# A change to a kernel

A Trainium2 kernel in raw Bass. Each change is traced through the code before it is run; then its result is given, and at the end why.

## The inputs

From the reference program:

~~~python
kernel_name = 'mk_adaln_ffn_d1_seqx_r4_5651e8'
_drawn_inputs = setup_inputs
def setup_inputs(seed: int=0):
    np.random.seed(seed)
    _w = jnp.asarray
    def _rec_inputs():
        import jax
        import jax.numpy as jnp
        _rk = jax.random.key(seed)
        x = 7.22e-05 + 1 * jax.random.normal(jax.random.fold_in(_rk, 1), (8, 512, 256), jnp.float32)
        _lenS = 512 - jax.random.randint(jax.random.fold_in(_rk, 7), (8,), 0, max(1, 512 // 4) + 1, jnp.int32)
        _lenS2 = 512 - jax.random.randint(jax.random.fold_in(_rk, 8), (8,), 0, max(1, 512 // 4) + 1, jnp.int32)
        cond_2048 = 0.997298 + 0.498944 * jax.random.normal(jax.random.fold_in(_rk, 11), (8, 512), jnp.float32)
        return (x, cond_2048)
    x, cond_2048 = _rec_inputs()
    def _L0_cond_setup():
        import jax, jax.numpy as jnp
        import numpy as np
        EPS_IN = 1e-05
        EPS_DM = 1e-08
        def _dcoef(weight, style):
            return jax.lax.rsqrt(jnp.einsum('oi,bi->bo', jnp.square(weight), jnp.square(style)) + EPS_DM)
        key = jax.random.key(seed)
        ks = jax.random.split(key, 7)
        B, S, H = (8, 256, 256)
        lim = 1.0 / np.sqrt(H)
        u = lambda k, shp: jax.random.uniform(k, shp, jnp.float32, -lim, lim)
        return {'x': jax.random.normal(ks[0], (B, S, H), jnp.float32), 'q_weight': u(ks[1], (H, H)), 'k_weight': u(ks[2], (H, H)), 'v_weight': u(ks[3], (H, H)), 'w_weight': u(ks[4], (H, H)), 'u_weight': u(ks[5], (H, H)), 'styles': jax.random.normal(ks[6], (B, 2 * H), jnp.float32) * 0.5 + 1.0, 'num_heads': 16}
    _L0_cond_all = _L0_cond_setup()
    _L0_cond_in = {k: v for k, v in _L0_cond_all.items() if k in ('q_weight', 'k_weight', 'v_weight', 'w_weight', 'u_weight')}
    del _L0_cond_all
    def _L0_ffn_setup():
        import jax, jax.numpy as jnp
        import numpy as np
        INT8_MAX = 127.0
        def _absmax_scale(x, axes):
            amax = jnp.max(jnp.abs(x), axis=axes, keepdims=True)
            return jnp.maximum(amax, 1e-12) / INT8_MAX
        key = jax.random.key(seed)
        k1, k2 = jax.random.split(key)
        lhs = jax.random.normal(k1, (4, 2048, 256), dtype=jnp.float32)
        rhs = jax.random.normal(k2, (256, 256), dtype=jnp.float32)
        return {'lhs': lhs, 'rhs': rhs}
    _L0_ffn_all = _L0_ffn_setup()
    _L0_ffn_in = {k: v for k, v in _L0_ffn_all.items() if k in ('rhs',)}
    del _L0_ffn_all
    return {'x': x, 'cond_2048': cond_2048, 'L0_cond_q_weight': _L0_cond_in['q_weight'], 'L0_cond_k_weight': _L0_cond_in['k_weight'], 'L0_cond_v_weight': _L0_cond_in['v_weight'], 'L0_cond_w_weight': _L0_cond_in['w_weight'], 'L0_cond_u_weight': _L0_cond_in['u_weight'], 'L0_ffn_rhs': _L0_ffn_in['rhs']}
def setup_inputs(seed=0):
    import zlib
    import numpy as np
    out = dict(_drawn_inputs(seed))
    spreads = {}
    factors = {}
    for name, (base, spread) in spreads.items():
        noise = np.random.default_rng([zlib.crc32(name.encode()), seed]).standard_normal(out[name].shape)
        drawn = base * np.exp(spread * noise) if base else spread * noise
        out[name] = jnp.asarray(drawn.astype(out[name].dtype))
    for name, factor in factors.items():
        out[name] = (out[name] * factor).astype(out[name].dtype)
    return out
~~~

## The kernel

This version passes the check below. Parts that the changes do not touch are left out, as marked.

~~~python
from contextlib import ExitStack
import concourse.bass as bass
from concourse import mybir
F32 = mybir.dt.float32
F32R = mybir.dt.float32r
BF16 = mybir.dt.bfloat16
I32 = mybir.dt.int32
ALU = mybir.AluOpType
ACT = mybir.ActivationFunctionType
AX = mybir.AxisListType
P = 128
INT8_MAX = 127.0
MAGIC = 1.5 * 2.0 ** 23
EPS_NORM, EPS_DEMOD, EPS_AMAX = 1e-5, 1e-8, 1e-12
SAFE_SCORE = 60.0
Q_PARTS = (0, 0, 1)
K_PARTS = (0, 1, 0)
PART_PRODUCTS = ((0, 0), (0, 1), (1, 0))
WQ, WK, WV, WW, WU = range(5)
class Tally:
    def __init__(self):
        self.count = 0
# ... lines 23 to 32 left out
                [("v", a, 0), ("rhs", 0, 2)]]
    if t == last:
        return [[("v", t, 1), ("v", t, 2)],
                [("v", t, 3), ("yqt", y, 1)],
                [("y", z, 0), ("ffn", y, 0), ("ffn", y, 1)],
                [("y", z, 1)],
                [("yqt", z, 0)],
                [("yqt", z, 1)],
                [("ffn", z, 0), ("ffn", z, 1)],
                [("y", t, 0), ("y", t, 1)]]
    ffn = [[("ffn", y, n)] if y >= 0 else [] for n in range(2)]
    return [[("v", t, 1), ("v", t, 2)],
            [("v", t, 3), ("xt", a, 0), ("xt", a, 1)] + ([("yqt", y, 1)] if y >= 0 else []),
            [("y", z, 0)] + ffn[0],
            [("q", a, 0), ("k", a, 0)],
            [("q", a, 1), ("k", a, 1)],
            [("y", z, 1), ("norms", a, 0)],
            ffn[1] + [("fold", a, 0)],
            [("v", a, 0), ("yqt", z, 0)]]
def adaln_ffn_kernel(nc, x, cond, wq, wk, wv, ww, wu, rhs, out):
    B, S, H = x.shape
    NH, D = 16, H // 16
    KT = S // P
    HC = H // P
    G = NH // 4
    HG = P // D
    NB = len(Q_PARTS)
    BIAS = NB * D
    ROWS = BIAS + 2
    HALF = P // 2
    NP = NH // 2
    GP = NP // HC
    DV = 32
    ROUNDS = G * KT
    UNITS = 2 * ROUNDS
    SUPER = ROUNDS // 2
    RING = 3
    NW = 3
    M_USES = NH * KT + 1
    STACK = 2 * 2 * NB * 16
    SHIFT = 2 * 2 * 16
    ORDER = [("cond", 0, 0), ("sums", 0, 0), ("xt", 0, 0), ("xt", 0, 1), ("sums", 0, 1), ("norms", 0, 0), ("fold", 0, 0),
             ("rows", 0, 0), ("rows", 0, 1)]
    PROLOGUE_USES = len(ORDER)
    for t in range(B):
        for fill in step_fills(t, B - 1):
            ORDER += fill
    USE = {key: n for n, key in enumerate(ORDER)}
    assert len(USE) == len(ORDER)
    zero_dram = nc.dram_tensor("zero_dram", (2, NP, S), F32).ap()
    rows_dram = nc.dram_tensor("rows_dram", (B, 3, H), F32).ap()
    ctx = ExitStack()
    with ctx:
        def sb(name, shape, dt=F32):
            return ctx.enter_context(nc.sbuf_tensor(name, shape, dt))
        def sem(name):
            return ctx.enter_context(nc.semaphore(name))
        ident = sb("ident", [P, P])
        ones = sb("ones", [P, P])
        head_ones = sb("head_ones", [P, 32], BF16)
        half = sb("half", [P, 1])
        wv_nat = sb("wv_nat", [P, HC, H])
        ww_t = sb("ww_t", [P, HC, H])
        wu_t = sb("wu_t", [P, HC, H])
        table = sb("table", [P, 1])
        first_batch = sb("first_batch", [B, P])
        qk_w = sb("qk_w", [P, 2, 2, HC, H], F32R)
        vs_w = sb("vs_w", [P, 2, HC, 2 * H], F32R)
        rhs_q = sb("rhs_q", [P, HC, H], BF16)
        rhs_amax = sb("rhs_amax", [P, HC])
        rhs_scale = sb("rhs_scale", [P, HC])
        rhs_inv = sb("rhs_inv", [P, HC])
        rhs_scale_row = sb("rhs_scale_row", [P, H])
        cond_t = sb("cond_t", [P, 2 * HC, B])
        cond_sq = sb("cond_sq", [P, 2 * HC, B])
        demod = sb("demod", [P, 5 * HC, B])
        demod_sum = sb("demod_sum", [P, 5 * HC, B])
        demod_t = sb("demod_t", [P, 5 * HC, B])
        cols = sb("cols", [P, B, 4])
        x_sb = sb("x_sb", [P, KT, H])
        rows = sb("rows", [P, 4, H])
        stats = sb("stats", [P, KT, 6])
        mv = sb("mv", [P, KT, 2])
        var_eps = sb("var_eps", [P, KT])
        rstd = sb("rstd", [P, KT])
        x_t = sb("x_t", [P, 2, HC, S], F32R)
        parts = sb("parts", [P, 4, 2, S], F32R)
        squares = sb("squares", [P, 4, S], BF16)
        norm_max = sb("norm_max", [P, 1])
# ... lines 122 to 133 left out
        probs = sb("probs", [P, RING, 4, S])
        in_half = sb("in_half", [P, 2])
        o_raw = sb("o_raw", [P, S])
        den = sb("den", [P, S])
        den_t = sb("den_t", [P, S])
        inv_den = sb("inv_den", [P, S // DV, 2])
        inv_t = den_t
        HALF_S = S // 2
        o_n = sb("o_n", [P, 2, S])
        probs_flat = probs[:, :, :, :].rearrange("p r j t -> p (r j t)")
        w_sq = probs_flat[:, 0:5 * HC * H].rearrange("p (m c i) -> p m c i", m=5, c=HC)
        zero_rows = probs_flat[0:2 * NP, 5 * HC * H:5 * HC * H + S]
        cond_nat = probs_flat[0:B, 5 * HC * H + S:5 * HC * H + S + 2 * H]
        y_q = sb("y_q", [P, KT, H])
        x_res = sb("x_res", [P, KT, H])
        res = sb("res", [P, KT, H])
        amax = sb("amax", [P, KT])
        y_scale = sb("y_scale", [P, 2, KT])
        y_inv = sb("y_inv", [P, KT])
        demod_rows = o_n[:, :, :].rearrange("p k h -> p (k h)")[0:B, 0:3 * H].rearrange(
            "b (m o) -> b m o", m=3)
        y_qt = sb("y_qt", [P, HC, S], BF16)
        y_int = sb("y_int", [P, KT, H], BF16)
        ident_b = sb("ident_b", [P, P], BF16)
        by_two = [y_q[:, :, :].rearrange("p (m c) i -> p m c i", m=2),
                  x_res[:, :, :].rearrange("p (m c) i -> p m c i", m=2)]
        w_nat = [by_two[0][:, 0, :, :], by_two[0][:, 1, :, :], wv_nat[:, :, :], by_two[1][:, 0, :, :], by_two[1][:, 1, :, :]]
        rhs_nat = res[:, 0:HC, :]
        rhs_t = skip[:, 1, 0:HC, :]
        rhs_diag = skip[:, 1, HC, :].rearrange("p (c o) -> p c o", c=HC)
        scores = ctx.enter_context(nc.psum_tensor("scores", [P, 4, S], F32))
        o_acc = ctx.enter_context(nc.psum_tensor("o_acc", [P, S], F32))
        work = ctx.enter_context(nc.psum_tensor("work", [P, NW, S], F32))
        def first_bank(m):
            return scores[:, m, :] if m < 4 else o_acc[:, :]
        w_loaded = [sem(f"w_loaded{m}") for m in range(5)]
        rhs_loaded, cond_loaded = sem("rhs_loaded"), sem("cond_loaded")
        first_x = [sem(f"first_x{i}") for i in range(2)]
        rows_stored, rows_loaded, style_loaded = sem("rows_stored"), sem("rows_loaded"), sem("style_loaded")
        x_loaded, res_loaded, pool_stored = sem("x_loaded"), sem("res_loaded"), sem("pool_stored")
        stack_loaded = [sem(f"stack_loaded{g}") for g in range(HC)]
        shift_loaded = sem("shift_loaded")
        zero_loaded = [sem(f"zero_loaded{par}") for par in range(2)]
        pool_setup, const_ready = sem("pool_setup"), sem("const_ready")
        k_cleared = sem("k_cleared")
        q_cleared = [sem(f"q_cleared{par}") for par in range(2)]
        demod_summed, root_ready, demod_ready = sem("demod_summed"), sem("root_ready"), sem("demod_ready")
        weight_ready, w_sq_ready, rhs_ready = sem("weight_ready"), sem("w_sq_ready"), sem("rhs_ready")
        first_rows = sem("first_rows")
        cond_ready, split_hi, split_done = sem("cond_ready"), sem("split_hi"), sem("split_done")
        first_ready, first_hi, wu_ready, ww_ready = sem("first_ready"), sem("first_hi"), sem("wu_ready"), sem("ww_ready")
        cols_ready, demod_rows_ready = sem("cols_ready"), sem("demod_rows_ready")
        work_ready, work_freed = sem("work_ready"), sem("work_freed")
        wvs_ready, wd_ready = sem("wvs_ready"), sem("wd_ready")
        var_ready, rstd_ready, xn_ready, xt_ready = sem("var_ready"), sem("rstd_ready"), sem("xn_ready"), sem("xt_ready")
        hi_ready, low_ready, zero_stored = sem("hi_ready"), sem("low_ready"), sem("zero_stored")
        squares_ready, norms_summed, norms_ready = sem("squares_ready"), sem("norms_summed"), sem("norms_ready")
        flag_ready, fold_ready, v_ready = sem("flag_ready"), sem("fold_ready"), sem("v_ready")
        m_ready, m_freed = sem("m_ready"), sem("m_freed")
        shift_ready, last_stored = sem("shift_ready"), sem("last_stored")
        inverse_ready, demod_step = sem("inverse_ready"), sem("demod_step")
        st_ready, exp_done, pv_done, o_saved = sem("st_ready"), sem("exp_done"), sem("pv_done"), sem("o_saved")
        den_ready = sem("den_ready")
        o_normed, yq_ready, yqt_ready = sem("o_normed"), sem("yq_ready"), sem("yqt_ready")
        last_normed = sem("last_normed")
        res_ready, res_added = sem("res_ready"), sem("res_added")
        last_added, integers_t, product_t = sem("last_added"), sem("integers_t"), sem("product_t")
        dve_step = sem("dve_step")
        unit_ready, half_ready = sem("unit_ready"), sem("half_ready")
        spare = sem("spare")
        block = ctx.enter_context(nc.Block())
        @block.sync
        def _(sp):
            def load_x(a):
                sp.dma_start(x_sb[:, :, :], x[a].rearrange("(k p) h -> p k h", p=P)).then_inc(x_loaded, 16)
                sp.dma_start(rows[:, 0, :], cond[a, 0:H].partition_broadcast(P)).then_inc(style_loaded, 16)
            def load_rows(a):
                sp.dma_start(rows[:, 1:4, :], rows_dram[a].partition_broadcast(P)).then_inc(rows_loaded, 16)
            def load_residual(z):
                sp.dma_start(x_res[:, :, :], x[z].rearrange("(k p) h -> p k h", p=P)).then_inc(res_loaded, 16)
            def wait(semaphore, value):
                sp.wait_ge(semaphore, value)
                sp.sem_inc(spare, 1)
            def zero_shift(par):
                for e in range(2):
                    sp.dma_start(q_stack[e * HALF + BIAS:e * HALF + ROWS, par, :, :].bitcast(F32), zero_dram[:, :, :]
                                 ).then_inc(zero_loaded[par], 16)
            def load_stack(a, n, part):
                g, is_k = n // 2, n % 2
                stack, which = (k_stack, K_PARTS) if is_k else (q_stack, Q_PARTS)
                wait((hi_ready, low_ready)[part], a * 4 + (n + 1))
                for j in range(NB):
                    if which[j] == part:
                        for e in range(2):
                            rows_of = slice(e * HALF + j * D, e * HALF + (j + 1) * D)
                            sp.dma_start(stack[rows_of, a % 2, g * GP:(g + 1) * GP, :].bitcast(F32),
                                         parts[e * HALF:(e + 1) * HALF, n, part, :].bitcast(F32)
                                         ).then_inc(stack_loaded[g], 16)
            def load_shift(a):
                wait(flag_ready, a + 1)
                small = sp.value_load(flag[0:1, 0:1], min_val=0, max_val=1)
                with sp.If(small == 1):
                    sp.sem_inc(shift_loaded, SHIFT)
                with sp.Else():
                    if a >= 2:
                        wait(zero_loaded[a % 2], a // 2 * 32)
                    wait(shift_ready, a + 1)
                    for j in range(2):
                        for e in range(2):
                            row = e * HALF + BIAS + j
                            sp.dma_start(q_stack[row:row + 1, a % 2, :, :].bitcast(F32),
                                         shift[e * NP:(e + 1) * NP, j, :].bitcast(F32)).then_inc(shift_loaded, 16)
                sp.nop()
            first = x[0].rearrange("(k p) h -> p k h", p=P)
            sp.dma_start(x_sb[:, 0:2, :], first[:, 0:2, :]).then_inc(first_x[0], 16)
            sp.dma_start(rows[:, 0, :], cond[0, 0:H].partition_broadcast(P)).then_inc(style_loaded, 16)
            sp.dma_start(x_sb[:, 2:4, :], first[:, 2:4, :]).then_inc(first_x[1], 16)
            sp.wait_ge(w_loaded[WK], 16)
            sp.wait_ge(first_x[0], 16)
            for m, w in ((WV, wv), (WW, ww), (WU, wu)):
                sp.dma_start(w_nat[m], w.rearrange("(c p) i -> p c i", p=P)).then_inc(w_loaded[m], 16)
            sp.dma_start(rhs_nat, rhs.rearrange("(c p) o -> p c o", p=P)).then_inc(rhs_loaded, 16)
            sp.wait_ge(xt_ready, 2)
            load_x(1)
            sp.wait_ge(q_cleared[0], 1)
            load_stack(0, 0, 0)
            load_stack(0, 0, 1)
            sp.wait_ge(k_cleared, 1)
            load_stack(0, 1, 1)
            load_stack(0, 2, 0)
            load_stack(0, 2, 1)
            load_stack(0, 3, 1)
            load_shift(0)
            sp.wait_ge(demod_rows_ready, 1)
            sp.dma_start(rows_dram[:, :, :], demod_rows[:, :, :]).then_inc(rows_stored, 16)
            sp.wait_ge(q_cleared[1], 1)
            sp.wait_ge(k_cleared, 2)
            sp.wait_ge(zero_stored, 16)
            for t in range(B):
                a, y = t + 1, t - 2
                if 2 <= a < B:
                    wait(exp_done, t * UNITS)
                    zero_shift(a % 2)
                if y >= 0:
                    wait(res_added, 2 * y)
                    load_residual(y)
                if a < B:
                    if t == 0:
                        wait(rows_stored, 16)
                    wait(v_ready, a * KT)
                    wait(wd_ready, a)
                    load_rows(a)
                    if a + 1 < B:
                        wait(work_ready, USE[("xt", a, 1)] + 1)
                        load_x(a + 1)
                    for n in range(4):
                        for part in range(2):
                            load_stack(a, n, part)
                    load_shift(a)
            for z in (B - 2, B - 1):
                wait(res_added, 2 * z)
                load_residual(z)
            for i in range(2):
                if i == 0:
                    sp.wait_ge(res_added, 2 * (B - 1) + 1)
                else:
                    sp.wait_ge(last_added, 1)
                sp.dma_start(out[B - 1, 2 * i * P:2 * (i + 1) * P, :].rearrange("(k p) h -> p k h", p=P),
                             res[:, 2 * i:2 * i + 2, :]).then_inc(last_stored, 16)
            sp.wait_ge(last_stored, 32)
            sp.wait_ge(pool_stored, 16 * (B - 1))
        @block.gpsimd
        def _(pool):
            nc.gpsimd.memset(ident[:, :], 0.0).then_inc(pool_setup, 1)
            pool.wait_ge(pool_setup, 1)
            nc.gpsimd.affine_select(out=ident[:, :], in_=ident[:, :], compare_op=ALU.not_equal, fill=1.0, base=0,
                                    pattern=[[-1, P]], channel_multiplier=1).then_inc(const_ready, 1)
            nc.gpsimd.memset(half[:, :], -0.5).then_inc(pool_setup, 1)
            nc.gpsimd.memset(ones[:, :], 1.0).then_inc(const_ready, 1)
            nc.gpsimd.memset(zero_rows, 0.0).then_inc(pool_setup, 1)
            pool.wait_ge(const_ready, 1)
            nc.gpsimd.tensor_copy(ident_b[:, :], ident[:, :]).then_inc(unit_ready, 1)
            nc.gpsimd.memset(first_batch[:, :], 0.0).then_inc(pool_setup, 1)
            pool.wait_ge(pool_setup, 4)
            nc.gpsimd.memset(first_batch[0:1, :], 1.0).then_inc(pool_setup, 1)
            nc.gpsimd.memset(k_stack[:, 0, :, :].bitcast(F32), 1.0).then_inc(k_cleared, 1)
            pool.wait_ge(pool_setup, 5)
            nc.gpsimd.dma_start(zero_dram.rearrange("j h t -> (j h) t"), zero_rows).then_inc(zero_stored, 16)
            nc.gpsimd.memset(v_aug[:, :, :, :], 1.0).then_inc(pool_setup, 1)
            pool.wait_ge(pool_setup, 6)
            def inverse_root(a):
                pool.wait_ge(var_ready, a + 1)
                nc.gpsimd.tensor_tensor(rstd[:, :], var_eps[:, :], half[:, :].broadcast_to([P, KT]), ALU.pow
                                        ).then_inc(rstd_ready, 1)
            def demodulation():
                some = slice(2 * HC, 5 * HC)
                root, square = demod[:, some, :], demod_t[:, some, :]
# ... lines 331 to 345 left out
            def scale_values(a):
                for c in range(HC):
                    last = nc.gpsimd.tensor_scalar(wv_scaled[:, c, :], wv_nat[:, c, :], cols[:, a, 2 + c:3 + c],
                                                   None, ALU.mult)
                last.then_inc(wvs_ready, 1)
            def demodulate_output(b):
                if b == 0:
                    pool.wait_ge(first_rows, 1)
                else:
                    pool.wait_ge(rows_loaded, b * 16)
                for c in range(HC):
                    last = nc.gpsimd.tensor_tensor(w_demod[:, b % 2, c, :], ww_t[:, c, :], rows[:, 2, :], ALU.mult)
                last.then_inc(wd_ready, 1)
            def square(a, n):
                pool.wait_ge(hi_ready, a * 4 + (n + 1))
                nc.gpsimd.tensor_tensor(squares[:, n, :], parts[:, n, 0, :], parts[:, n, 0, :], ALU.mult
                                        ).then_inc(squares_ready, 1)
            def add_residual(z):
                pool.wait_ge(res_loaded, z * 16 + 16)
                for i in range(1 if z == B - 1 else 2):
                    two = slice(2 * i, 2 * i + 2)
                    pool.wait_ge(res_ready, z * 2 + (i + 1))
                    nc.gpsimd.tensor_tensor(res[:, two, :], res[:, two, :], x_res[:, two, :], ALU.add
                                            ).then_inc(res_added, 1)
            def store(z):
                pool.wait_ge(res_added, z * 2 + 2)
                pool.sem_inc(spare, 1)
                nc.gpsimd.dma_start(out[z].rearrange("(k p) h -> p k h", p=P), res[:, :, :]).then_inc(pool_stored, 16)
# ... lines 374 to 403 left out
        def _(act):
            act.dma_start(cond_nat, cond[:, :]).then_inc(cond_loaded, 16)
            for m, w in ((WQ, wq), (WK, wk)):
                act.dma_start(w_nat[m], w.rearrange("(c p) i -> p c i", p=P)).then_inc(w_loaded[m], 16)
            act.wait_ge(const_ready, 2)
            nc.scalar.activation(table[:, :], ones[:, 0:1], ACT.Sqrt)
            def squared(m):
                act.wait_ge(weight_ready, m + 1)
                nc.scalar.activation(w_sq[:, m, :, :], first_bank(m).rearrange("p (c o) -> p c o", c=HC), ACT.Square
                                     ).then_inc(w_sq_ready, 1)
            def rounded(m, dst, done):
                nc.scalar.activation(dst, first_bank(m).rearrange("p (c o) -> p c o", c=HC), ACT.Copy).then_inc(done, 1)
            def roots(chunks, done):
                act.wait_ge(demod_summed, done)
                nc.scalar.activation(demod[:, chunks, :], demod_sum[:, chunks, :], ACT.Sqrt).then_inc(root_ready, 1)
            def first_features(c):
                use = USE[("xt", 0, c)]
                act.wait_ge(work_ready, use + 1)
                nc.scalar.activation(x_t[:, 0, c, :], work[:, use % NW, :], ACT.Copy).then_inc(first_hi, 1)
            squared(WQ)
            squared(WK)
            rounded(WQ, qk_w[:, 0, WQ, :, :], split_hi)
            rounded(WK, qk_w[:, 0, WK, :, :], split_hi)
            roots(slice(0, 2 * HC), 1)
            squared(WV)
            squared(WW)
            squared(WU)
            rounded(WV, vs_w[:, 0, :, 0:H], split_hi)
            first_features(0)
            first_features(1)
            rounded(WU, wu_t[:, :, :], wu_ready)
            rounded(WW, ww_t[:, :, :], ww_ready)
            def high_part(a, n):
                if a == 0:
                    bank = scores[:, n, :]
                    act.wait_ge(first_ready, n + 1)
                    if n == 0:
                        act.wait_ge(cols_ready, 1)
                else:
                    use = USE[("k" if n % 2 else "q", a, n // 2)]
                    bank = work[:, use % NW, :]
                    act.wait_ge(work_ready, use + 1)
                    act.wait_ge(stack_loaded[n // 2], a * STACK)
                scale = cols[:, a, n // 2:n // 2 + 1] if n % 2 == 0 else 1.0
                nc.scalar.activation(parts[:, n, 0, :], bank, ACT.Copy, scale=scale).then_inc(hi_ready, 1)
            def load_first_keys(n, j):
                for e in range(2):
                    rows_of = slice(e * HALF + j * D, e * HALF + (j + 1) * D)
                    act.dma_start(k_stack[rows_of, 0, n // 2 * GP:(n // 2 + 1) * GP, :].bitcast(F32),
                                  parts[e * HALF:(e + 1) * HALF, n, 0, :].bitcast(F32)).then_inc(stack_loaded[n // 2], 16)
            def exponentials(r):
                for u in (2 * r, 2 * r + 1):
                    act.wait_ge(st_ready, u + 1)
                    if u % 2 == 0 and r >= RING:
                        act.wait_ge(pv_done, r - RING + 1)
                    pair = 2 * (u % 2)
                    nc.scalar.activation(probs[:, r % RING, pair:pair + 2, :], scores[:, pair:pair + 2, :],
                                         ACT.Exp).then_inc(exp_done, 1)
            def save_first(pair):
                act.wait_ge(pv_done, KT * (2 * pair + 1))
                if pair > 0:
                    act.wait_ge(o_normed, pair)
                nc.scalar.activation(o_raw[:, :], o_acc[:, :], ACT.Copy, scale=in_half[:, 0:1])
                nc.scalar.activation(den[:, :], o_acc[:, :], ACT.Copy, scale=in_half[:, 1:2]).then_inc(o_saved, 1)
            high_part(0, 0)
            high_part(0, 1)
            act.wait_ge(hi_ready, 2)
            act.wait_ge(k_cleared, 1)
            act.sem_inc(spare, 1)
            load_first_keys(1, 0)
            roots(slice(2 * HC, 5 * HC), 2)
            load_first_keys(1, 2)
            high_part(0, 2)
            high_part(0, 3)
            act.wait_ge(hi_ready, 4)
            act.sem_inc(spare, 1)
            load_first_keys(3, 0)
            load_first_keys(3, 2)
            nc.scalar.activation(table[:, :], ones[:, 0:1], ACT.Exp)
            use = USE[("fold", 0, 0)]
            act.wait_ge(work_ready, use + 1)
            nc.scalar.activation(vs_w[:, 0, :, H:2 * H], work[:, use % NW, :].rearrange("p (c o) -> p c o", c=HC), ACT.Copy
                                 ).then_inc(first_hi, 1)
            act.wait_ge(zero_stored, 16)
            act.wait_ge(half_ready, 1)
            act.sem_inc(spare, 1)
            for t in range(B):
                a = t + 1
                for i in range(SUPER):
                    exponentials(t * ROUNDS + 2 * i)
                    if i in (2, 6):
                        save_first(2 * t + i // 4)
                    exponentials(t * ROUNDS + 2 * i + 1)
                    if a < B:
                        if i == 3:
# ... lines 499 to 503 left out
            for i in range(2):
                act.wait_ge(integers_t, i + 1)
                nc.scalar.activation(y_qt[:, :, 2 * i * P:2 * (i + 1) * P],
                                     scores[:, 2 + i, :].rearrange("p (c t) -> p c t", c=HC), ACT.Copy, bias=-MAGIC
                                     ).then_inc(yqt_ready, 1)
        @block.vector
        def _(dve):
            chain, taken = Tally(), Tally()
            def link(instruction):
                instruction.then_inc(dve_step, 1)
                chain.count += 1
                dve.wait_ge(dve_step, chain.count)
            def ready(*key):
                use = USE[key]
                assert use == taken.count, key
                taken.count += 1
                dve.wait_ge(work_ready, use + 1)
                return work[:, use % NW, :]
            def split(hi, lo, value):
                link(nc.vector.tensor_copy(hi, value))
                link(nc.vector.tensor_tensor(lo, value, hi, ALU.subtract))
            def modulate(a):
                dve.wait_ge(x_loaded, a * 16)
                dve.wait_ge(style_loaded, a * 16 + 16)
                link(nc.vector.tensor_tensor(x_sb[:, :, :], x_sb[:, :, :],
                                             rows[:, 0, :].unsqueeze(1).broadcast_to([P, KT, H]), ALU.mult))
            def measure():
                for k in range(KT):
                    last = nc.vector.bn_stats(stats[:, k, :], x_sb[:, k, :])
                link(last)
                dve.sem_inc(spare, 1)
                for k in range(KT):
                    last = nc.vector.bn_aggr(mv[:, k, :], stats[:, k, :])
                link(last)
                nc.vector.tensor_scalar(var_eps[:, :], mv[:, :, 1], EPS_NORM, None, ALU.add).then_inc(var_ready, 1)
            def normalise_x(a):
                dve.wait_ge(rstd_ready, a + 1)
                for k in range(KT):
                    last = nc.vector.tensor_scalar(x_sb[:, k, :], x_sb[:, k, :], mv[:, k, 0:1], rstd[:, k:k + 1],
                                                   ALU.subtract, ALU.mult)
                last.then_inc(xn_ready, 1)
            def features(a, c):
                split(x_t[:, 0, c, :], x_t[:, 1, c, :], ready("xt", a, c))
                dve.sem_inc(work_freed, 1)
                dve.sem_inc(xt_ready, 1)
            def low_part(a, n):
# ... lines 550 to 552 left out
                if n % 2:
                    nc.vector.tensor_tensor(parts[:, n, 1, :], bank, parts[:, n, 0, :], ALU.subtract
                                            ).then_inc(low_ready, 1)
                else:
                    nc.vector.scalar_tensor_tensor(parts[:, n, 1, :], bank, cols[:, a, g:g + 1],
                                                   parts[:, n, 0, :], ALU.mult, ALU.subtract
                                                   ).then_inc(low_ready, 1)
                if a > 0:
                    dve.wait_ge(low_ready, a * 4 + (n + 1))
                    dve.sem_inc(work_freed, 1)
            def skip_matrix(a):
                bank = ready("fold", a, 0).rearrange("p (c o) -> p c o", c=HC)
                split(vs_w[:, 0, :, H:2 * H], vs_w[:, 1, :, H:2 * H], bank)
                dve.sem_inc(work_freed, 1)
                dve.sem_inc(fold_ready, 1)
# ... lines 568 to 581 left out
            def largest_norms(a):
                dve.wait_ge(norms_summed, a + 1)
                nc.vector.reduce_max(norm_max[:, :], work[:, USE[("norms", a, 0)] % NW, :], AX.X
                                     ).then_inc(norms_ready, 1)
# ... lines 586 to 618 left out
            def add_second(pair):
                dve.wait_ge(pv_done, KT * (2 * pair + 2))
                dve.wait_ge(o_saved, 2 * pair + 1)
                nc.vector.scalar_tensor_tensor(den[:, :], o_acc[:, :], in_half[:, 0:1], den[:, :], ALU.mult, ALU.add
                                               ).then_inc(den_ready, 1)
                nc.vector.scalar_tensor_tensor(o_raw[:, :], o_acc[:, :], in_half[:, 1:2], o_raw[:, :], ALU.mult, ALU.add
                                               ).then_inc(o_saved, 1)
            def invert(pair):
                dve.wait_ge(den_ready, pair + 1)
                link(nc.vector.transpose(den_t[:, :], den[:, :]))
                by_half = den_t[:, :].rearrange("p (b e d) -> p b e d", e=2, d=D)
                for e in range(2):
                    last = nc.vector.reciprocal(inv_den[:, :, 1 - e], by_half[:, :, e, 0])
                link(last)
                link(nc.vector.transpose(inv_t[:, :].rearrange("p (b e d) -> p b e d", e=2, d=D),
                                         inv_den[:, :, :].unsqueeze(3).broadcast_to([P, S // DV, 2, D])))
            def normalise(pair):
                if pair == 0:
                    dve.wait_ge(rows_stored, 16)
                dve.wait_ge(o_saved, 2 * pair + 2)
                if pair < 2 * B - 1:
                    nc.vector.tensor_tensor(o_n[:, pair % 2, :], o_raw[:, :], inv_t[:, :], ALU.mult).then_inc(o_normed, 1)
                else:
                    for i in range(2):
                        tokens = slice(i * HALF_S, (i + 1) * HALF_S)
                        nc.vector.tensor_tensor(o_n[:, pair % 2, tokens], o_raw[:, tokens], inv_t[:, tokens], ALU.mult
                                                ).then_inc(last_normed, 1)
            def add_skip(z, i):
                two = slice(2 * i, 2 * i + 2)
                if z == B - 1:
                    dve.wait_ge(product_t, i + 1)
                    bank = work[:, USE[("y", z, i)] % NW, :]
                else:
                    bank = ready("y", z, i)
                link(nc.vector.tensor_tensor(y_q[:, two, :], bank.rearrange("p (k o) -> p k o", k=2),
                                             skip[:, z % 2, two, :], ALU.add))
                if z < B - 1:
                    dve.sem_inc(work_freed, 1)
# ... lines 657 to 676 left out
            def integers(z, i):
                link(nc.vector.tensor_scalar(y_qt[:, :, 2 * i * P:2 * (i + 1) * P],
                                             ready("yqt", z, i).rearrange("p (c t) -> p c t", c=HC), -INT8_MAX, None,
                                             ALU.max))
                dve.sem_inc(yqt_ready, 1)
                dve.sem_inc(work_freed, 1)
# ... lines 683 to 713 left out
            def right_integers():
                nc.vector.tensor_scalar(rhs_q[:, :, :], ready("rhs", 0, 1).rearrange("p (c o) -> p c o", c=HC), MAGIC,
                                        None, ALU.subtract).then_inc(work_freed, 1)
            def right_scales():
                nc.vector.tensor_copy(rhs_scale_row[:, :], ready("rhs", 0, 2)[:, 0:H]).then_inc(work_freed, 1)
# ... lines 719 to 731 left out
            nc.vector.tensor_tensor(cond_sq[:, :, :], cond_t[:, :, :], cond_t[:, :, :], ALU.mult).then_inc(cond_ready, 1)
            def rest(m, hi, lo, done):
                dve.wait_ge(split_hi, done)
                nc.vector.tensor_tensor(lo, first_bank(m).rearrange("p (c o) -> p c o", c=HC), hi, ALU.subtract
                                        ).then_inc(split_done, 1)
            def sums(i, chunks):
                n = chunks.stop - chunks.start
                link(nc.vector.tensor_scalar(demod_sum[:, chunks, :],
                                             ready("sums", 0, i)[:, 0:n * B].rearrange("p (c b) -> p c b", b=B),
                                             EPS_DEMOD, None, ALU.add))
                dve.sem_inc(work_freed, 1)
                dve.sem_inc(demod_summed, 1)
# ... lines 744 to 783 left out
            with nc.allow_low_precision("only for the bound of the scores"):
                for n in (2, 3):
                    dve.wait_ge(hi_ready, n + 1)
                    nc.vector.tensor_tensor(squares[:, n, :], parts[:, n, 0, :], parts[:, n, 0, :], ALU.mult
                                            ).then_inc(squares_ready, 1)
            low_part(0, 2)
# ... lines 790 to 811 left out
            for t in range(B):
# ... lines 813 to 825 left out
                if t == B - 1:
# ... lines 827 to 839 left out
                    product(z, 1)
                    taken.count += 2
                    break
                features(a, 0)
# ... lines 844 to 866 left out
                if z >= 0:
                    add_skip(z, 1)
                else:
                    right_integers()
                bound_flag(a)
                normalise(2 * t)
                if z >= 0:
                    quantise(z, 1)
                if y >= 0:
                    product(y, 1)
                skip_matrix(a)
                v_and_skip(a, 0)
                row_shift(a)
                if t == 0:
                    right_scales()
                if z >= 0:
                    integers(z, 0)
            add_second(2 * B - 1)
            invert(2 * B - 1)
            normalise(2 * B - 1)
            for i in range(2):
                add_skip(B - 1, i)
                quantise(B - 1, i)
            product(B - 1, 0)
            product(B - 1, 1)
            dve.wait_ge(res_loaded, 16 * B)
            nc.vector.tensor_tensor(res[:, 2:4, :], res[:, 2:4, :], x_res[:, 2:4, :], ALU.add).then_inc(last_added, 1)
        @block.tensor
        def _(pe):
            def transpose(dst, src, rows=P):
                return nc.tensor.transpose(dst, src, ident[0:rows, 0:rows])
            def claim(*key):
                use = USE[key]
                if use >= NW:
                    pe.wait_ge(work_freed, use - NW + 1)
                return work[:, use % NW, :]
            def scores_of(r):
                t, g, kt = r // ROUNDS, r % ROUNDS // KT, r % KT
                if r % ROUNDS == 0 and t >= 2:
                    pe.wait_ge(zero_loaded[t % 2], t // 2 * 32)
                if r % (ROUNDS // HC) == 0:
                    pe.wait_ge(stack_loaded[r % ROUNDS // (ROUNDS // HC)], t * STACK + STACK)
                for u in (2 * r, 2 * r + 1):
                    if u >= 2:
                        pe.wait_ge(exp_done, u - 1)
                    head = 4 * (g // 2) + 2 * (u % 2) + g % 2
                    for e in range(2):
                        top = e * HALF
                        last = nc.tensor.matmul(scores[:, 2 * (u % 2) + e, :],
                                                k_stack[top:top + ROWS, t % 2, head, kt * P:(kt + 1) * P],
                                                q_stack[top:top + ROWS, t % 2, head, :], start=True, stop=True)
                    last.then_inc(st_ready, 1)
            def values_of(r):
                t, g, kt = r // ROUNDS, r % ROUNDS // KT, r % KT
                if g == 0:
                    pe.wait_ge(v_ready, t * KT + kt + 1)
                if kt == 0 and r > 0:
                    pe.wait_ge(o_saved, r // KT)
                pe.wait_ge(exp_done, 2 * r + 2)
                for j in range(4):
                    last = nc.tensor.matmul(o_acc[DV * j:DV * (j + 1), :], v_aug[:, kt, 4 * g + j, :],
                                            probs[:, r % RING, 2 * (j % 2) + j // 2, :], start=(kt == 0), stop=(kt == KT - 1))
                last.then_inc(pv_done, 1)
            def x_transposed(a, c):
                if c == 0:
                    pe.wait_ge(xn_ready, a + 1)
                bank = claim("xt", a, c)
                for k in range(KT):
                    last = transpose(bank[:, k * P:(k + 1) * P], x_sb[:, k, c * P:(c + 1) * P])
                last.then_inc(work_ready, 1)
            def projected(kind, a, g):
                if kind == "q" and g == 0:
                    pe.wait_ge(xt_ready, a * 2 + 2)
                m = WQ if kind == "q" else WK
                if a == 0:
                    pe.wait_ge(split_done, m + 1)
                    if g == 1:
                        pe.wait_ge(split_done, 3)
                        pe.wait_ge(ww_ready, 1)
                    bank, done = scores[:, 2 * g + m, :], first_ready
                else:
                    bank, done = claim(kind, a, g), work_ready
                operands = [(qk_w[:, i, m, c, g * P:(g + 1) * P], x_t[:, j, c, :])
                            for c in range(HC) for i, j in PART_PRODUCTS]
                for n, (lhs, right) in enumerate(operands):
                    last = nc.tensor.matmul(bank, lhs, right, start=(n == 0), stop=(n == len(operands) - 1))
                last.then_inc(done, 1)
            def skip_matrix(a):
                pe.wait_ge(wvs_ready, a + 1)
                if a == 0:
                    pe.wait_ge(wu_ready, 1)
                bank = claim("fold", a, 0)
                for hc in range(HC):
                    for c in range(HC):
                        last = nc.tensor.matmul(bank[:, hc * H:(hc + 1) * H], wv_scaled[:, c, hc * P:(hc + 1) * P],
                                                wu_t[:, c, :], start=(c == 0), stop=(c == HC - 1))
                last.then_inc(work_ready, 1)
            def values(b, k):
                if k == 0:
                    pe.wait_ge(fold_ready, b + 1)
                bank = claim("v", b, k)
                operands = [(x_t[:, i, c, k * P:(k + 1) * P], vs_w[:, j, c, :])
                            for c in range(HC) for i, j in PART_PRODUCTS]
                for n, (lhs, right) in enumerate(operands):
                    last = nc.tensor.matmul(bank, lhs, right, start=(n == 0), stop=(n == len(operands) - 1))
                last.then_inc(work_ready, 1)
            def norms(a):
                pe.wait_ge(squares_ready, a * 4 + 4)
                bank = claim("norms", a, 0)
                for n in range(4):
                    last = nc.tensor.matmul(bank[32 * n:32 * (n + 1), :], head_ones[:, :], squares[:, n, :],
                                            start=True, stop=True)
                last.then_inc(norms_summed, 1)
            def norms_transposed(a):
                pe.wait_ge(norms_ready, a + 1)
                bank = work[:, USE[("norms", a, 0)] % NW, :]
                transpose(bank[0:1, 0:P], norm_max[:, :]).then_inc(work_ready, 1)
            def row_maxima(a, uses_done):
                pe.wait_ge(flag_ready, a + 1)
                pe.sem_inc(spare, 1)
                small = pe.value_load(flag[0:1, 0:1], min_val=0, max_val=1)
                with pe.If(small == 1):
                    pe.sem_inc(m_ready, M_USES)
                with pe.Else():
                    pe.wait_ge(work_freed, uses_done)
                    for g in range(HC):
                        pe.wait_ge(stack_loaded[g], a * STACK + STACK)
                    for k in range(KT):
                        for h in range(NH):
                            n = k * NH + h
                            if n >= NW:
                                pe.wait_ge(m_freed, a * M_USES + (n - NW + 1))
                            rows_of = slice(h // NP * HALF, h // NP * HALF + BIAS)
                            nc.tensor.matmul(work[:, n % NW, :], q_stack[rows_of, a % 2, h % NP, k * P:(k + 1) * P],
                                             k_stack[rows_of, a % 2, h % NP, :], start=True, stop=True
                                             ).then_inc(m_ready, 1)
                    pe.wait_ge(m_freed, a * M_USES + (M_USES - 1))
                    for k in range(KT):
                        last = transpose(work[0:NH, 0, k * P:(k + 1) * P], row_max[:, k, :])
                    last.then_inc(m_ready, 1)
                    pe.wait_ge(m_freed, a * M_USES + M_USES)
                    pe.wait_ge(shift_loaded, a * SHIFT + SHIFT)
                pe.nop()
            def transpose_pair(bank, src, i, done):
                for c in range(HC):
                    for k in range(2):
                        last = transpose(bank[:, (2 * c + k) * P:(2 * c + k + 1) * P],
                                         src[:, 2 * i + k, c * P:(c + 1) * P])
                last.then_inc(done, 1)
            def output(z, i):
                pe.wait_ge(o_normed, 2 * z + 2)
                if i == 0:
                    pe.wait_ge(wd_ready, z + 1)
                bank = claim("y", z, i)
                for k in range(2):
                    tok = slice((2 * i + k) * P, (2 * i + k + 1) * P)
                    for c in range(HC):
                        last = nc.tensor.matmul(bank[:, k * H:(k + 1) * H], o_n[:, c, tok], w_demod[:, z % 2, c, :],
                                                start=(c == 0), stop=(c == HC - 1))
                last.then_inc(work_ready, 1)
            def last_output(z, i, c):
                if c == 0:
                    pe.wait_ge(o_normed, 2 * z + 1)
                    pe.wait_ge(wd_ready, z + 1)
                    bank = claim("y", z, i)
                else:
                    pe.wait_ge(last_normed, i + 1)
                    bank = work[:, USE[("y", z, i)] % NW, :]
# ... lines 1035 to 1052 left out
            def int_product(z, i):
                pe.wait_ge(yqt_ready, z * 2 + (i + 1))
                if z == B - 1:
                    bank, done = scores[:, i, :], product_t
                else:
                    bank, done = claim("ffn", z, i), work_ready
                for k in range(2):
                    tok = slice((2 * i + k) * P, (2 * i + k + 1) * P)
                    for c in range(HC):
                        last = nc.tensor.matmul(bank[:, k * H:(k + 1) * H], y_qt[:, c, tok], rhs_q[:, c, :],
                                                start=(c == 0), stop=(c == HC - 1))
                last.then_inc(done, 1)
            def right_features():
                pe.wait_ge(rhs_loaded, 16)
                bank = claim("rhs", 0, 0)
                for kc in range(HC):
                    for c in range(HC):
                        last = transpose(bank[:, c * H + kc * P:c * H + (kc + 1) * P],
                                         rhs_nat[:, kc, c * P:(c + 1) * P])
                last.then_inc(work_ready, 1)
            def right_integers():
                pe.wait_ge(rhs_ready, 1)
                bank = claim("rhs", 0, 1)
                for c in range(HC):
                    for kc in range(HC):
                        last = transpose(bank[:, kc * H + c * P:kc * H + (c + 1) * P],
                                         rhs_t[:, c, kc * P:(kc + 1) * P])
                last.then_inc(work_ready, 1)
            def right_scales():
                bank = claim("rhs", 0, 2)
                for c in range(HC):
                    last = nc.tensor.matmul(bank[:, c * P:(c + 1) * P], ones[:, :], rhs_diag[:, c, :],
                                            start=True, stop=True)
                last.then_inc(work_ready, 1)
# ... lines 1087 to 1151 left out
            def rows_of_first():
                pe.wait_ge(demod_rows_ready, 1)
                bank = claim("row", 0, 0)
                nc.tensor.matmul(bank[:, :], first_batch[:, :], demod_rows[:, 0:2, :].rearrange("b m o -> b (m o)"),
                                 start=True, stop=True).then_inc(work_ready, 1)
                bank = claim("row", 0, 1)
                nc.tensor.matmul(bank[:, 0:H], first_batch[:, :], demod_rows[:, 2, :],
                                 start=True, stop=True).then_inc(work_ready, 1)
            def keep_clock(bank, n):
                for _ in range(n):
                    nc.tensor.matmul(bank[:, 0:P], ones[:, :], ident[:, :], start=True, stop=True)
# ... lines 1163 to 1170 left out
            def transposed(m):
                pe.wait_ge(w_loaded[m], 16)
                for oc in range(HC):
                    for c in range(HC):
                        dst = first_bank(m)[:, c * H + oc * P:c * H + (oc + 1) * P]
                        if m in (WQ, WK):
                            dst = dst.rearrange("p (e d r) -> p e r d", e=2, d=D)
                        last = transpose(dst, w_nat[m][:, oc, c * P:(c + 1) * P])
                last.then_inc(weight_ready, 1)
            def summed(bank, m, at):
                pe.wait_ge(w_sq_ready, m + 1)
                style = 0 if m <= WV else HC
                for g in range(HC):
                    for c in range(HC):
                        last = nc.tensor.matmul(bank[:, (at * HC + g) * B:(at * HC + g + 1) * B],
                                                w_sq[:, m, c, g * P:(g + 1) * P], cond_sq[:, style + c, :],
                                                start=(c == 0), stop=(c == HC - 1))
                return last
# ... lines 1189 to 1221 left out
            for t in range(B):
                for i in range(SUPER):
                    r = t * ROUNDS + 2 * i
                    scores_of(r)
                    if r > 0:
# ... lines 1227 to 1231 left out
                    fill(t, i)
            values_of(B * ROUNDS - 2)
            values_of(B * ROUNDS - 1)
            def keep_busy(n):
                for _ in range(n):
                    nc.tensor.matmul(o_acc[:, 0:P], ones[:, :], ident[:, :], start=True, stop=True)
# ... lines 1238 to 1247 left out
_INS = ['x', 'cond_2048', 'L0_cond_q_weight', 'L0_cond_k_weight', 'L0_cond_v_weight', 'L0_cond_w_weight',
        'L0_cond_u_weight', 'L0_ffn_rhs']
def kernel(**inputs):
# ... lines 1251 to 1256 left out
    for name in _INS:
        a = _np.ascontiguousarray(inputs[name])
        arrays[f"in_{name}_dram"] = a
        args.append(nc.dram_tensor(f"in_{name}_dram", a.shape, _mybir.dt.from_np(a.dtype), kind="ExternalInput").ap())
    shape = inputs['x'].shape
    o = nc.dram_tensor("out_0_dram", shape, _mybir.dt.float32, kind="ExternalOutput").ap()
# ... lines 1263 to 1266 left out
~~~

## The check

Each version is built for the chip and then run in the instruction-level simulator with its race detector on. The run must end, and the outputs must be finite and agree with the reference within bounds. A version can fail by a data race, a semaphore race, a deadlock, NaN or inf, wrong values, a read of memory that it has not written, or a refusal by the build. The simulator fills memory that was never written with NaN and refuses most reads of bytes that still belong to an earlier tile.

## Change 1, to the kernel above

~~~diff
--- before.py
+++ after.py
@@ -71,6 +71,8 @@
     M_USES = NH * KT + 1
     STACK = 2 * 2 * NB * 16
     SHIFT = 2 * 2 * 16
+    LANES = 4
+    LANE_HALF = 2 * 2 * NB // LANES
     ORDER = [("cond", 0, 0), ("sums", 0, 0), ("xt", 0, 0), ("xt", 0, 1), ("sums", 0, 1), ("norms", 0, 0), ("fold", 0, 0),
              ("rows", 0, 0), ("rows", 0, 1)]
     PROLOGUE_USES = len(ORDER)
@@ -172,6 +174,7 @@
         rows_stored, rows_loaded, style_loaded = sem("rows_stored"), sem("rows_loaded"), sem("style_loaded")
         x_loaded, res_loaded, pool_stored = sem("x_loaded"), sem("res_loaded"), sem("pool_stored")
         stack_loaded = [sem(f"stack_loaded{g}") for g in range(HC)]
+        lane_loaded = [sem(f"lane_loaded{n}") for n in range(LANES)]
         shift_loaded = sem("shift_loaded")
         zero_loaded = [sem(f"zero_loaded{par}") for par in range(2)]
         pool_setup, const_ready = sem("pool_setup"), sem("const_ready")
@@ -201,6 +204,12 @@
         dve_step = sem("dve_step")
         unit_ready, half_ready = sem("unit_ready"), sem("half_ready")
         spare = sem("spare")
+        def wait_stack(engine, a, g):
+            if a == 0:
+                engine.wait_ge(stack_loaded[g], STACK)
+            else:
+                for lane in lane_loaded:
+                    engine.wait_ge(lane, 16 * LANE_HALF * (2 * (a - 1) + g + 1))
         block = ctx.enter_context(nc.Block())
         @block.sync
         def _(sp):
@@ -218,6 +227,7 @@
                 for e in range(2):
                     sp.dma_start(q_stack[e * HALF + BIAS:e * HALF + ROWS, par, :, :].bitcast(F32), zero_dram[:, :, :]
                                  ).then_inc(zero_loaded[par], 16)
+            issued = Tally()
             def load_stack(a, n, part):
                 g, is_k = n // 2, n % 2
                 stack, which = (k_stack, K_PARTS) if is_k else (q_stack, Q_PARTS)
@@ -226,9 +236,14 @@
                     if which[j] == part:
                         for e in range(2):
                             rows_of = slice(e * HALF + j * D, e * HALF + (j + 1) * D)
+                            done = stack_loaded[g]
+                            if a > 0:
+                                done = lane_loaded[issued.count % LANES]
+                                if issued.count >= LANES:
+                                    wait(done, 16 * (issued.count // LANES))
+                                issued.count += 1
                             sp.dma_start(stack[rows_of, a % 2, g * GP:(g + 1) * GP, :].bitcast(F32),
-                                         parts[e * HALF:(e + 1) * HALF, n, part, :].bitcast(F32)
-                                         ).then_inc(stack_loaded[g], 16)
+                                         parts[e * HALF:(e + 1) * HALF, n, part, :].bitcast(F32)).then_inc(done, 16)
             def load_shift(a):
                 wait(flag_ready, a + 1)
                 small = sp.value_load(flag[0:1, 0:1], min_val=0, max_val=1)
@@ -443,7 +458,7 @@
                     use = USE[("k" if n % 2 else "q", a, n // 2)]
                     bank = work[:, use % NW, :]
                     act.wait_ge(work_ready, use + 1)
-                    act.wait_ge(stack_loaded[n // 2], a * STACK)
+                    wait_stack(act, a - 1, n // 2)
                 scale = cols[:, a, n // 2:n // 2 + 1] if n % 2 == 0 else 1.0
                 nc.scalar.activation(parts[:, n, 0, :], bank, ACT.Copy, scale=scale).then_inc(hi_ready, 1)
             def load_first_keys(n, j):
@@ -905,7 +920,7 @@
                 if r % ROUNDS == 0 and t >= 2:
                     pe.wait_ge(zero_loaded[t % 2], t // 2 * 32)
                 if r % (ROUNDS // HC) == 0:
-                    pe.wait_ge(stack_loaded[r % ROUNDS // (ROUNDS // HC)], t * STACK + STACK)
+                    wait_stack(pe, t, r % ROUNDS // (ROUNDS // HC))
                 for u in (2 * r, 2 * r + 1):
                     if u >= 2:
                         pe.wait_ge(exp_done, u - 1)
@@ -990,7 +1005,7 @@
                 with pe.Else():
                     pe.wait_ge(work_freed, uses_done)
                     for g in range(HC):
-                        pe.wait_ge(stack_loaded[g], a * STACK + STACK)
+                        wait_stack(pe, a, g)
                     for k in range(KT):
                         for h in range(NH):
                             n = k * NH + h
~~~

### Trace

1. The diff, hunk by hunk.
 - Constants: `LANES = 4`, `LANE_HALF = 2 * 2 * NB // LANES`.
 - Semaphores: four new ones, `lane_loaded[0..3]`; `stack_loaded` stays.
 - Helper `wait_stack(engine, a, g)`: for a = 0 it waits on `stack_loaded[g]`, otherwise on all four lanes.
 - SP queue: `issued = Tally()` beside `load_stack`.
 - `load_stack`: for a > 0 each transfer increments a lane, after a wait on that lane; addresses are unchanged.
 - ACT `high_part`: the wait before rewriting `parts[:, n, 0, :]` becomes `wait_stack(act, a - 1, n // 2)`.
 - PE `scores_of`: the wait before reading `k_stack` and `q_stack` becomes `wait_stack`.
 - PE `row_maxima`: likewise, inside the Else branch.

2. Constants. NB = 3, so 2 * 2 * 3 = 12 transfers per half and LANE_HALF = 12 // 4 = 3, with no remainder. STACK = 192 = 12 * 16 agrees. Does `load_stack` really issue 12 per half? For q, parts (0,0,1) give two j on part 0 and one on part 1, times two e: 4 + 2 = 6. For k, (0,1,0) gives 4 + 2 = 6. The half g holds n = 2g and 2g + 1, so 12.

3. Lane assignment. For a ≥ 1 the SP loop is `for n in range(4): for part in range(2)`, so all of g = 0 precedes all of g = 1. Batch 1 takes counts 0..11 for g = 0 and 12..23 for g = 1. Twelve is a multiple of 4, so every half starts on lane 0 and gives each lane exactly three transfers.
 - First trip: count 0, lane 0, no wait; counts 1, 2 and 3 open the other lanes.
 - Count 4: lane 0, wait 16 * 1. Count 11: lane 3, wait 32, leaving 48 on completion.
 - Middle trip, batch 4, g = 1: the counts start at 24 * 3 + 12 = 84, lane 0, wait 16 * 21 = 336; the half ends at 16 * 24 = 384 per lane.
 - Last, batch 7: counts 144..167; the last wait is 16 * 41 = 656 and the final value is 672.

4. Targets in `wait_stack`: 48 * (2(a - 1) + g + 1). For a = 1, g = 0 this is 48; a = 1, g = 1 gives 96; a = 4, g = 1 gives 48 * 8 = 384; a = 7, g = 1 gives 48 * 14 = 672. Each equals the value found in step 3, so no target exceeds what is issued.

5. Can a later transfer's partial increments meet such a wait early? The DMA page of the Trainium skill warns that two transfers in flight on one semaphore can fill each other's count, because engines finish separately. Here the second transfer of a lane is issued only after `wait(done, 16 * (issued.count // LANES))`, which is the full total of all earlier ones on that lane. At most one transfer per lane is in flight, so reaching 48k means that 3k whole transfers landed. Waiting on all four lanes covers the twelve of the half. Closed by that wait line.

6. Batch 0 keeps the shared semaphore. SP issues (0,0,0) with 4, (0,0,1) with 2 and (0,1,1) with 2, all for g = 0; ACT adds `load_first_keys(1, 0)` and `(1, 2)` with 4: 12 transfers, 192. For g = 1 the counts are the same with n = 2 and 3. The wait is for 192, now the lifetime total of `stack_loaded[g]`, since batches above 0 leave it. Only full completion of all twelve can reach it. `done = stack_loaded[g]` is set first and overridden only for a > 0, so batch 0 does not advance `issued`.

7. Source reuse in `high_part`. The old wait for batch a was `a * STACK`, that is, all loads of batches 0..a-1 of that half. The new one is `wait_stack(act, a - 1, n // 2)`. At a = 1 it is `stack_loaded[g]` at 192, the same value. At a = 2, g = 0 the lanes must reach 48, which is the end of batch 1's first half; at a = 7, g = 1 they must reach 48 * 12 = 576, the end of batch 6. Each covers every transfer that reads `parts[:, n, :, :]` of the previous batch, both parts.
 `parts[:, n, 1, :]` is written by DVE in `low_part`, whose opening lines are left out. It reads `parts[:, n, 0, :]` and subtracts it. Whether it waits on `hi_ready`, or names `stack_loaded`, lies in those lines and is not judged.

8. Destination reuse. Does splitting completion lose an order on the stack slot a % 2? For a ≥ 2 SP first waits `exp_done` at t * UNITS with t = a - 1, so every score unit of batch a - 2 has been evaluated and its matmuls have read the slot. That wait stands before `load_stack` and is untouched. The rows of q and k data are 0..47 of each 64-row half; zero and shift rows are 48 and 49. These ranges are disjoint.

9. PE reads. In `scores_of` ROUNDS = 16 and HC = 2, so the wait falls at r % 16 = 0 with g = 0 and at 8 with g = 1. For rounds 0..7 the local g is 0 or 1 and head is 0..3, in the first half of eight heads; for rounds 8..15 head is 4..7. The half index matches `g * GP` with GP = 4. At t = 1 the waits are 48 and 96, at t = 7 they are 624 and 672. `row_maxima` waits for both halves before reading all heads, so lanes at 96 for a = 1.

10. Deadlock by the new SP waits? The lane wait depends only on DMAs already issued from the same queue, and issued DMAs wait on nothing. The `hi_ready` and `low_ready` waits keep their order (n ascending, hi then low), and no other engine increments a lane. A cycle ACT → SP → ACT would need `high_part(a, n)` to wait for a transfer that needs `high_part(a, n)`; it waits for batch a - 1, whose inputs came earlier. In the Else branch PE waits for lanes that SP issues before `load_shift`, so neither holds the other.

11. Build matters. `wait_stack` is defined ahead of the block and after `lane_loaded`; `issued` and `wait` are in scope for `load_stack`. The declared semaphores number about 80 with four more, against the 256 on the core in the Trainium skill's overview, of which some are reserved. `spare` gains SP increments and no printed line waits on it. No buffer grows, and consecutive waits on one engine are plain instructions.

12. Weighing. The riskiest new access is the read of `k_stack` and `q_stack` at t ≥ 1 through four lane counts; it is closed by the per-lane wait before each issue together with 12 being divisible by 4. The leftover risk is a left-out wait on `stack_loaded` for a later batch, which would hang; no printed line shows one. The forecast is that the version should end with the same values and pass.

Verdict before the run: it passes the check (chance of passing: 91 in 100).

### Result

The version passed the check. It also gave the right result on a Trainium2 chip.

## Why change 1 passed

A near version failed with a semaphore race:

~~~text
SemaphoreRace: SP (I-142) waits for semaphore $115 stack_loaded0 >= 208, which can be met by SP (I-135) (incremented it to 208) and also by SP (I-138) (incremented it to 256): on hardware the wait may pass after either.
~~~

From that version to this one (the hunks that bear on the fault; 4 others are left out):

~~~diff
--- before.py
+++ after.py
@@ -174,4 +175,5 @@
         x_loaded, res_loaded, pool_stored = sem("x_loaded"), sem("res_loaded"), sem("pool_stored")
         stack_loaded = [sem(f"stack_loaded{g}") for g in range(HC)]
+        lane_loaded = [sem(f"lane_loaded{n}") for n in range(LANES)]
         shift_loaded = sem("shift_loaded")
         zero_loaded = [sem(f"zero_loaded{par}") for par in range(2)]
@@ -203,4 +205,10 @@
         unit_ready, half_ready = sem("unit_ready"), sem("half_ready")
         spare = sem("spare")
+        def wait_stack(engine, a, g):
+            if a == 0:
+                engine.wait_ge(stack_loaded[g], STACK)
+            else:
+                for lane in lane_loaded:
+                    engine.wait_ge(lane, 16 * LANE_HALF * (2 * (a - 1) + g + 1))
         block = ctx.enter_context(nc.Block())
         @block.sync
@@ -221,9 +229,4 @@
                                  ).then_inc(zero_loaded[par], 16)
             issued = Tally()
-            def room_for_stack(a):
-                ahead = issued.count - UNDER_WAY
-                issued.count += 1
-                if ahead >= 0:
-                    wait(stack_loaded[ahead // (2 * 2 * NB)], a * STACK + (ahead % (2 * 2 * NB) + 1) * 16)
             def load_stack(a, n, part):
                 g, is_k = n // 2, n % 2
@@ -233,10 +236,13 @@
                     if which[j] == part:
                         for e in range(2):
+                            rows_of = slice(e * HALF + j * D, e * HALF + (j + 1) * D)
+                            done = stack_loaded[g]
                             if a > 0:
-                                room_for_stack(a)
-                            rows_of = slice(e * HALF + j * D, e * HALF + (j + 1) * D)
+                                done = lane_loaded[issued.count % LANES]
+                                if issued.count >= LANES:
+                                    wait(done, 16 * (issued.count // LANES))
+                                issued.count += 1
                             sp.dma_start(stack[rows_of, a % 2, g * GP:(g + 1) * GP, :].bitcast(F32),
-                                         parts[e * HALF:(e + 1) * HALF, n, part, :].bitcast(F32)
-                                         ).then_inc(stack_loaded[g], 16)
+                                         parts[e * HALF:(e + 1) * HALF, n, part, :].bitcast(F32)).then_inc(done, 16)
             def load_shift(a):
                 wait(flag_ready, a + 1)
@@ -296,5 +302,4 @@
                         wait(work_ready, USE[("xt", a, 1)] + 1)
                         load_x(a + 1)
-                    issued.count = 0
                     for n in range(4):
                         for part in range(2):
~~~

The change could most easily have broken at the point where SP throttles itself: a wait for part of a stream of transfers. It holds because of `done = lane_loaded[issued.count % LANES]` with `wait(done, 16 * (issued.count // LANES))`. The second transfer on a lane is issued only after every earlier one on it has landed, so each lane value that is waited for has one possible cause.

The near version shows what this prevents. Its `room_for_stack` waited on the shared `stack_loaded`. At a = 1, ahead = 0 the target is 192 + 16 = 208, while four transfers are out. The message says that I-135 may bring the semaphore to 208 and I-138 to 256, and that the wait may pass after either. The Trainium skill's DMA page gives the same rule: engines finish separately, so two transfers in flight on one semaphore can fill each other's count.

The consumers stay exact. A half has 12 transfers and starts at a multiple of 4, so each lane gains 3 × 16 = 48, which `wait_stack` asks of all four lanes. With `issued.count = 0` gone, counts run on across batches, matching these cumulative targets. Batch 0 may still have several transfers on `stack_loaded[g]`, but its only target is the full 192, which needs all twelve.

The trace in hindsight. The forecast was right. Steps 3 and 5 decided it: one transfer per lane in flight, and twelve divisible by four. The recount gives the same figures: last lane wait 656, final value 672, and 576 for the `parts` reuse at a = 7.

The run settles, for the simulator and the paths it executed, the doubt about a left-out wait on `stack_loaded` for a later batch: such a wait there would have hung. Step 7 left the opening of `low_part` unjudged, and the run raised no race there. The result also states a right output on a chip for this version; no chip run of the near version is shown.

To carry over. When a wait for part of a stream of DMAs is added, check whether another transfer in flight increments the same semaphore; if the stream is split over several semaphores, recount each one's share at every point where a consumer waits.
